# A change to a kernel

A Trainium2 kernel in raw Bass. Each change is traced through the code before it is run; then its result is given, and at the end why.

## The inputs

From the reference program:

~~~python
kernel_name = 'mk_flamingo_gated_d4_seqx_r4_766c80'
~~~

The reference program's inputs, by name, type and shape:

~~~text
x: float32 [4, 512, 512]
ctx_1024: float32 [4, 512, 256]
fside_BxSx2_0: float32 [4, 512, 2]
g_xattn: float32 [4]
g_ffn: float32 [4]
L0_xattn_Wq: float32 [512, 512]
L0_xattn_bq: float32 [512]
L0_xattn_Wk: float32 [256, 512]
L0_xattn_bk: float32 [512]
L0_xattn_Wv: float32 [256, 512]
L0_xattn_bv: float32 [512]
L0_xattn_Wkv_dca: float32 [256, 1024]
L0_xattn_bkv_dca: float32 [1024]
L0_xattn_qn_w: float32 [32]
L0_xattn_qn_b: float32 [32]
L0_xattn_kn_w: float32 [32]
L0_xattn_kn_b: float32 [32]
L0_xattn_kn_dca_w: float32 [32]
L0_xattn_kn_dca_b: float32 [32]
L0_xattn_Wo: float32 [512, 512]
L0_xattn_bo: float32 [512]
L0_ffn_up_weight: float32 [2048, 512]
L0_ffn_down_weight: float32 [512, 2048]
L0_ffn_up_scale: float32 [2048]
L0_ffn_down_scale: float32 [512]
L0_ffn_output_scale: float32 [1]
L1_xattn_Wq: float32 [128, 256]
L1_xattn_bq: float32 [128]
L1_xattn_Wk: float32 [128, 256]
L1_xattn_bk: float32 [128]
L1_ffn_weight: int8 [512, 512]
L1_ffn_w_scale: float32 [512, 1]
L1_ffn_bias: float32 [512]
L2_xattn_in_proj_w: float32 [512, 256]
L2_xattn_conv_w: float32 [512, 4]
L2_xattn_conv_b: float32 [512]
L2_xattn_x_proj_w: float32 [48, 512]
L2_xattn_dt_proj_w: float32 [512, 16]
L2_xattn_dt_proj_b: float32 [512]
L2_xattn_A_log: float32 [512, 16]
L2_xattn_D: float32 [512]
L2_ffn_gate_w: float32 [8, 512]
L2_ffn_w_gate: float32 [8, 512, 352]
L2_ffn_w_up: float32 [8, 512, 352]
L2_ffn_w_down: float32 [8, 352, 512]
L3_xattn_Wq: float32 [512, 512]
L3_xattn_Wkv: float32 [256, 1024]
L3_xattn_Wout: float32 [512, 512]
L3_xattn_bout: float32 [512]
L3_ffn_Wsh_up: float32 [2, 512, 256]
L3_ffn_Wsh_down: float32 [2, 256, 512]
L3_ffn_Wrt_up: float32 [16, 512, 256]
L3_ffn_Wrt_down: float32 [16, 256, 512]
L3_ffn_W_router: float32 [512, 16]
~~~

## The kernel

This version passes the check below. Parts that the changes do not touch are left out, as marked.

~~~python
from contextlib import ExitStack
import numpy as np
import concourse.bass as bass
from concourse import mybir
F32 = mybir.dt.float32
F16 = mybir.dt.float16
I8 = mybir.dt.int8
I32 = mybir.dt.int32
U32 = mybir.dt.uint32
ACT = mybir.ActivationFunctionType
ALU = mybir.AluOpType
AX = mybir.AxisListType
P = 128
B, S, D, C = 4, 512, 512, 256
T = B * S
NT = T // P
TPB = S // P
# ... lines 18 to 24 left out
    def __init__(self, engine, sem, base=0):
        self.engine, self.sem, self.base, self.n = engine, sem, base, 0
# ... lines 27 to 30 left out
class Env:
# ... lines 32 to 34 left out
    def sem(self, name):
        self.names += 1
        handle = self.live.enter_context(self.nc.semaphore(f"{name}_{self.names}"))
        self.sems.append(handle)
        return handle
# ... lines 40 to 59 left out
def tiles_of(nc, ctx, tag):
    def sb(name, shape, dt=F32):
        return ctx.enter_context(nc.sbuf_tensor(f"{tag}_{name}", shape, dt))
    def ps(name, shape, dt=F32):
        return ctx.enter_context(nc.psum_tensor(f"{tag}_{name}", shape, dt))
# ... lines 65 to 69 left out
def setup_block(nc, env):
# ... lines 71 to 79 left out
    with ExitStack() as ctx:
# ... lines 81 to 104 left out
        def _(act):
# ... lines 106 to 108 left out
            nc.scalar.activation(env.ctx_hi[:], ctx32[:], ACT.Copy, scale=SC).then_inc(hi_done, 1)
# ... lines 110 to 121 left out
        last = nc.vector.bn_aggr(out=agg[:, t, :], in_=env.stats[:, t, :])
# ... lines 123 to 125 left out
def norm_block(nc, env, y_hi, y_lo, rows=None, fresh=False):
    NY = 4
    with ExitStack() as ctx:
        env.count += 1
        sb, ps = tiles_of(nc, ctx, f"ln{env.count}")
# ... lines 131 to 139 left out
        def _(sp):
            if rows is not None:
                for t in range(NT):
                    sp.wait_ge(y_ready, t + 1)
                    sp.dma_start(rows[t * P:(t + 1) * P, :], y[:, t % NY, :]).then_inc(row_out[t % NY], 16)
# ... lines 145 to 195 left out
def router_block(nc, env, y_hi, y_lo, w_router, n_exp, coef, routing, th, down_scale, renorm, shared):
    gates, slot, step_expert, step_token = routing
    NS = step_expert.shape[1]
    with ExitStack() as ctx:
        env.count += 1
        sb, ps = tiles_of(nc, ctx, f"rt{env.count}")
        sem = env.sem
# ... lines 203 to 209 left out
        both, tri, ones = sb("both", [P, NT, n_exp], F16), sb("tri", [P, P], F16), sb("ones", [P, P], F16)
        before, where = sb("before", [P, NT, n_exp]), sb("where", [P, NT, n_exp])
# ... lines 212 to 233 left out
        def _(pool):
# ... lines 235 to 238 left out
            nc.gpsimd.memset(ones[:], 1.0).then_inc(tri_done, 1)
# ... lines 240 to 244 left out
        def _(act):
            act.wait_ge(w_in, 16)
            nc.scalar.activation(w_hi[:], w32[:], ACT.Copy, scale=SW).then_inc(hi_done, 1)
# ... lines 248 to 350 left out
def experts_block(nc, env, y_hi, y_lo, w_up, w_down, kind, n_exp, inner, coef):
# ... lines 352 to 359 left out
    with ExitStack() as ctx:
        env.count += 1
        sb, ps = tiles_of(nc, ctx, f"ex{env.count}")
# ... lines 363 to 422 left out
        def _(act):
            def split_hi(e, w, reuse):
# ... lines 425 to 428 left out
                for s, d in zip(src, dst):
                    if binary:
                        nc.scalar.activation(d, s, ACT.Sign).then_inc(w_hi, 1)
                    else:
                        nc.scalar.activation(d, s, ACT.Copy, scale=SW).then_inc(w_hi, 1)
# ... lines 434 to 591 left out
def routed_block(nc, env, rows, slots_out, w_up, w_down, kind, inner, routing, final):
# ... lines 593 to 604 left out
    with ExitStack() as ctx:
        env.count += 1
        sb, ps = tiles_of(nc, ctx, f"mo{env.count}")
# ... lines 608 to 620 left out
        sem = env.sem
# ... lines 622 to 761 left out
        def _(act):
            def y_high(s, w, reuse):
# ... lines 764 to 766 left out
                nc.scalar.activation(y16[0][:, w, :, :], pT[:], ACT.Copy,
                                     scale=SY).then_inc(yh_done, 1)
            def up_high(s, w, j, reuse):
# ... lines 770 to 772 left out
                nc.scalar.activation(up16[0][:, w, j, :, :], up32[:, w, j, :, :], ACT.Copy, scale=SW).then_inc(up_hi, 1)
            def down_high(s, w, reuse):
# ... lines 775 to 777 left out
                for a, b in zip(down_pieces(dn16[0], w), down_pieces(dn32, w)):
                    nc.scalar.activation(a, b, ACT.Copy, scale=SW).then_inc(dn_hi, 1)
            def chunk(s, w, c, first, early):
# ... lines 781 to 791 left out
                nc.scalar.activation(mid16[0][0:n, w, c, :], mid[0:n, q, :], ACT.Copy, scale=smid).then_inc(hi_done, 1)
            def results(s, w):
                act.wait_ge(stored[w], 8 * turns(s, w))
                for h in range(HS):
                    act.wait_ge(dn_done, HS * s + h + 1)
                    nc.scalar.activation(o32[:, w, h, :], po[h][:], ACT.Copy).then_inc(o_done, 1)
# ... lines 798 to 814 left out
            for t in range(NT):
                act.wait_ge(back_in[t % NBK], 32 * (t // NBK + 1))
                nc.scalar.activation(back[:, t % NBK, 0, :], back[:, t % NBK, 0, :], ACT.Copy, scale=gates[:, t, 0:1]
# ... lines 818 to 871 left out
def layer_ffn(nc, env, index):
    ins = env.ins
    with ExitStack() as ctx:
# ... lines 875 to 877 left out
        rows = nc.dram_tensor(f"normalised{index}", (T, D), F32, kind="Internal").ap()
        norm_block(nc, env, y_hi, y_lo, rows, fresh=index == 2)
# ... lines 880 to 883 left out
        def keep(name, shape, dt):
            return ctx.enter_context(nc.sbuf_tensor(f"{name}{env.count}", shape, dt))
# ... lines 886 to 888 left out
        slots_out = nc.dram_tensor(f"slot_results{index}", (NS * SLOTS, D), F32, kind="Internal").ap()
        router = ins["gate_w_t"] if index == 2 else ins["W_router"]
        router_block(nc, env, y_hi, y_lo, router, n_exp, coef, routing, th, 1.0 / (smid * SW), index == 2, shared)
        if index == 2:
            routed_block(nc, env, rows, slots_out, [ins["w_gate"], ins["w_up"]], ins["w_down"], "silu", 352, routing, False)
        else:
            experts_block(nc, env, y_hi, y_lo, [ins["exp_up"]], ins["exp_down"], "gelu", shared, 256, coef)
            routed_block(nc, env, rows, slots_out, [ins["exp_up"]], ins["exp_down"], "gelu", 256, routing, True)
def attention_weights_block(nc, env, w, rope):
    H, HD = (32, 16) if rope else (16, 32)
# ... lines 899 to 904 left out
    with ExitStack() as ctx:
# ... lines 906 to 909 left out
        rows = sb("rows", [w["nb"], D])
# ... lines 911 to 913 left out
        sem = env.sem
# ... lines 915 to 927 left out
        def _(sp):
            for key, name, kk in jobs:
                sp.dma_start(stage[key][:], ins[name].rearrange("(k p) n -> p k n", p=P)).then_inc(w_in[key], 16)
            for i, name in enumerate(w["bias"]):
                sp.dma_start(rows[i:i + 1, :], ins[name].rearrange("(a n) -> a n", a=1)).then_inc(rows_in, 16)
# ... lines 933 to 948 left out
        def _(pool):
# ... lines 950 to 974 left out
            if not rope:
# ... lines 976 to 982 left out
                for i, src in enumerate((env.ctx_hi, env.ctx_lo)):
                    v = src[:].rearrange("p k (b s) -> p k b s", s=S)
                    for k in range(KC):
                        g.tensor_copy(w["cm"][:, i, k, :, 0:TAIL], v[:, k, :, S - P:S - P + TAIL])
                        last = g.tensor_copy(w["cd"][:, i, k, :, TAIL:P], v[:, k, :, S - P + TAIL:S])
# ... lines 988 to 996 left out
        def _(act):
            def high(key):
# ... lines 999 to 1002 left out
                nc.scalar.activation(w[key][0][:], stage[key][:], ACT.Copy, scale=SW).then_inc(hi_done[key], 1)
            high("v")
            act.wait_ge(bias_ready, 1)
            nc.scalar.activation(rhi[:], rows[:], ACT.Copy, scale=SW).then_inc(bias_hi, 1)
# ... lines 1007 to 1019 left out
        def _(dve):
# ... lines 1021 to 1024 left out
            if not rope:
                r3 = rows[0:3, :].rearrange("p (h d) -> p h d", d=HD)
# ... lines 1027 to 1049 left out
            v.scalar_tensor_tensor(out=rlo[:], in0=rows[:], scalar=SW, in1=rhi[:], op0=ALU.mult,
                                   op1=ALU.subtract).then_inc(bias_lo, 1)
            dve.wait_ge(root_done, 1)
            ch.link(v.reciprocal(rstd[:], rstd[:]))
# ... lines 1054 to 1102 left out
        last = nc.tensor.matmul(out, row, bias, start=(n == 0), stop=(n == total - 1))
# ... lines 1104 to 1110 left out
def attention_project_block(nc, env, w, rope):
    H, HD = (32, 16) if rope else (16, 32)
    SK = 2048 // H
    NCH = 2048 // P
    with ExitStack() as ctx:
        env.count += 1
        sb, ps = tiles_of(nc, ctx, f"ap{env.count}")
# ... lines 1118 to 1124 left out
        pt = ps("t", [P, KD, P])
        pk, pq, pv = ps("k", [P, 2, D]), ps("q", [P, 2, D]), ps("v", [P, D])
        pst = ps("st", [P, 2, D])[:].bitcast(F16).rearrange("p b (c q) -> p (b c) q", q=P)
        stk, stq = w["stk"], w["stq"]
        slot, before, used = [], [], {}
        for t in range(NT):
            s = 2 if not rope and t % TPB == TPB - 1 else t % 2
            slot.append(s)
            before.append(used.get(s))
            used[s] = t
        sem = env.sem
# ... lines 1136 to 1269 left out
        def _(act):
            def square(done, out, mm, src, t, scale):
                act.wait_ge(mm, t + 1)
                if t:
                    act.wait_ge(ssk_done if src is pk else ssq_done, t)
                nc.scalar.activation(out[:, 0, :], src[:, t % 2, :], ACT.Square, scale=scale).then_inc(done, 1)
            def roots(done, ss, sums, t, eps, scale):
                act.wait_ge(sums, t + 1)
                nc.scalar.activation(ss[:], ss[:], ACT.Sqrt, bias=eps[:, :], scale=1.0 / (HD * scale * scale)
                                     ).then_inc(done, 1)
            def high_k(t):
                act.wait_ge(k_fin, t + 1)
                if before[t] is not None:
# ... lines 1283 to 1285 left out
                nc.scalar.activation(dst, src, ACT.Copy).then_inc(k_hi, 1)
            def high_q(t):
# ... lines 1288 to 1292 left out
                nc.scalar.activation(dst, src, ACT.Copy).then_inc(q_hi, 1)
            def copy_k(t):
# ... lines 1295 to 1297 left out
                nc.scalar.activation(kto[:, t % 2], pst, ACT.Copy).then_inc(k_ev, 1)
            def y_high(t):
# ... lines 1300 to 1302 left out
                nc.scalar.activation(y_h[:, t % 2], pt[:], ACT.Copy, scale=SY).then_inc(yh_done, 1)
            y_high(0)
            for t in range(NT):
# ... lines 1306 to 1308 left out
                else:
# ... lines 1310 to 1312 left out
                    nc.scalar.activation(vf[:, t % 2, :], pv[:], ACT.Copy, scale=1.0 / (SC * SW)).then_inc(v_read, 1)
# ... lines 1314 to 1355 left out
        def _(dve):
# ... lines 1357 to 1378 left out
            def sums(squares, done, ss, f2, t):
                dve.wait_ge(squares, t + 1)
                v.tensor_reduce(ss[:], heads(f2[:, 0, :]), AX.X, ALU.add).then_inc(done, 1)
            def scaled(rt, ss, src, f, t, read, lows):
                dve.wait_ge(rt, t + 1)
                ch.link(v.reciprocal(ss[:], ss[:]))
# ... lines 1385 to 1408 left out
            for t in range(NT):
# ... lines 1410 to 1414 left out
                else:
                    sums(sqk, ssk_done, ssk, k2, t)
                    values(t)
                    scaled(rtk, ssk, pk, kf, t, k_read, k_lo)
                    sums(sqq, ssq_done, ssq, q2, t)
# ... lines 1420 to 1429 left out
def attention_core_block(nc, env, w, rope):
    H, HD = (32, 16) if rope else (16, 32)
    VC, GH, NP = 32, 4, 2
    NG = H // GH
    MAIN = S if rope else S - 16
    SQK, SM = 64.0, 256.0
    SCALE = float(HD) ** -0.5
    NOUT = 1 if rope else 2
    NR = GH * NOUT
    PTB = 4 if rope else 6
    UPG, NMG = TPB * NP, GH * TPB
# ... lines 1441 to 1447 stand in the diff
        sb, ps = tiles_of(nc, ctx, f"ac{env.count}")
        KT, QT = w["KT"] + [sb("KT1", [P, TPB, 16, P], F16)], w["QT"] + [sb("QT1", [P, 16, S], F16)]
        if rope:
            Vc = w["Vc"]
            V = [sb(f"V{i}", [P, TPB, H, VC]) for i in range(2)]
        else:
            V = [w["Vc"][:].rearrange("p j (h d) -> p j h d", d=HD),
                 sb("Vc1", [P, TPB, D])[:].rearrange("p j (h d) -> p j h d", d=HD)]
            Vd = [w["Vdc"][:].rearrange("p (h d) -> p h d", d=HD), sb("Vdc1", [P, D])[:].rearrange("p (h d) -> p h d", d=HD)]
            ones, which = sb("ones", [P, VC]), sb("which", [P, VC])
            psum3 = sb("psum3", [P, NP, 2, S])
            tmp = sb("tmp", [P, TPB, GH, HD])
        PT = sb("PT", [P, PTB, 2, S])
        oT = sb("oT", [P, 1 if rope else 3, S])
        A = sb("A", [P, TPB, D])
        nmax, mx = sb("nmax", [P, 2, TPB, GH, NOUT]), sb("mx", [P, 2, TPB, NR], F16)
        mrow = sb("mrow", [NR, 2, S], F16)
# ... lines 1465 to 1471 stand in the diff
        v_in = [env.dma_sem("v_in0"), env.dma_sem("v_in1")]
        v_ready, row_in, a_out = sem("v_ready"), [sem("row_in0"), sem("row_in1")], sem("a_out")
# ... lines 1474 to 1479 stand in the diff
        p_added = sem("p_added")
        const_done = sem("core_consts")
        block = ctx.enter_context(nc.Block())
        def of_maximum(m):
            g, r = divmod(m, NMG)
            pair, r = divmod(r, 2 * TPB)
            j, i = divmod(r, 2)
            return g, j, 2 * pair + i
        def of_unit(n):
            g, u = divmod(n, UPG)
            return g, u // NP, u % NP
        def maxima_of(n):
            return range(AHEAD + 2 * n, min(TM, AHEAD + 2 * n + 2))
        def loads(b):
            return (b + 1) // 2 if b % 2 else b // 2
        at_rows = {g * UPG - LEAD: g for g in range(1, TG)}
        ring, use = {}, []
        for m in range(AHEAD):
            use.append(("max", m))
# ... lines 1499 to 1517 stand in the diff
        @block.sync
        def _(sp):
            whole = a_done if rope else a_sum
            for g in range(TG):
                b = g // NG
                sp.wait_ge(rows_ev, g + 1)
                for i in range(2):
# ... lines 1525 to 1528 left out
                if g % NG == 1 and b:
                    sp.wait_ge(whole, b * NG)
                    sp.dma_start(w["a_d"][b - 1], A[:]).then_inc(a_out, 16)
            sp.wait_ge(whole, B * NG)
# ... lines 1533 to 1535 left out
        def _(pool):
# ... lines 1537 to 1544 left out
            def load_values(b):
# ... lines 1546 to 1548 left out
                else:
                    g.dma_start(V[b % 2], src).then_inc(v_in[b % 2], 16)
                    g.dma_start(Vd[b % 2], w["vd_d"][b].rearrange("p (h d) -> p h d", d=HD)).then_inc(v_in[b % 2], 16)
            def spread(b):
                if b:
                    pool.wait_ge(v_in[0], 16 * b)
                if b >= 2:
                    pool.wait_ge(pv_done, (b - 1) * UB)
# ... lines 1557 to 1565 left out
            def partial_sums(G, kt):
                for p in range(NP):
                    n = G * UPG + kt * NP + p
                    pool.wait_ge(exp_done, n + 1)
                    if kt == 1:
                        if G:
                            pool.wait_ge(sum_mm, G)
                        first = PT[:, (n - NP) % PTB]
                    else:
                        pool.wait_ge(p_added, G * 2 * NP + p + 1)
                        first = psum3[:, p]
                    g.tensor_tensor(psum3[:, p], first, PT[:, n % PTB], ALU.add).then_inc(p_added, 1)
            def combine(G):
                pool.wait_ge(b_done, G + 1)
                c0 = G % NG * GH * HD
                av = A[:, :, c0:c0 + GH * HD].rearrange("p j (h d) -> p j h d", d=HD)
# ... lines 1582 to 1599 left out
            else:
                load_values(1)
                g.memset(ones[:], 0.0)
                ch.link(g.memset(which[:], 0.0))
                g.memset(ones[:, 0:1], 1.0)
                ch.link(g.tensor_copy(which[:, 0:2], w["mask"][:]))
                g.sem_inc(const_done, 1)
                output_weights()
                for G in range(TG):
                    b = G // NG
# ... lines 1610 to 1615 stand in the diff
                    partial_sums(G, 2)
                    if G:
                        combine(G - 1)
                combine(TG - 1)
# ... lines 1620 to 1631 stand in the diff
                if m % (NG * NMG) == 0 and b:
                    pe.wait_ge(kq_in[b % 2], 16 * (1 + TPB) * loads(b))
                slot, previous = ring["max", m]
                reader_of(previous)
                c, base, n = chunk(g, i)
                nc.tensor.matmul(psM[:, slot, :], QT[b % 2][base:base + n, c, j * P:(j + 1) * P], KT[b % 2][base:base + n, :, c, :],
                                 start=True, stop=True).then_inc(s_done, 1)
            def more(n):
                for m in maxima_of(n):
                    scores(m)
            def maxima_rows(g):
                pe.wait_ge(m_ready, g + 1)
                slot, previous = ring["rows", g]
                reader_of(previous)
                out = psM[:, slot, :].bitcast(F16)
# ... lines 1647 to 1649 left out
            def scores_t(n):
                if n >= TU:
                    return
                g, kt, p = of_unit(n)
                b = g // NG
                if n % UPG == 0:
                    pe.wait_ge(row_in[g % 2], 32 * (g // 2 + 1))
                if n >= 2:
                    pe.wait_ge(exp_done, n - 1)
                for i in range(2):
                    c, base, k = chunk(g, 2 * p + i)
                    last = nc.tensor.matmul(psS[:, 2 * (n % 2) + i, :], KT[b % 2][base:base + k, kt, c, :],
                                            QT[b % 2][base:base + k, c, :], start=True, stop=True)
                last.then_inc(sT_done, 1)
            def values(n):
                g, kt, _ = of_unit(n)
                b = g // NG
                if n + 1 - NP == b * UB:
                    if rope:
                        pe.wait_ge(v_ready, b + 1)
                    elif b:
                        pe.wait_ge(v_in[b % 2], 32 * loads(b))
                if kt == 0 and g:
                    pe.wait_ge(o_ev, g)
                pe.wait_ge(exp_done, n + 1)
                for m in range(n + 1 - NP, n + 1):
                    for i in range(2):
                        r = 2 * of_unit(m)[2] + i
# ... lines 1678 to 1714 stand in the diff
            for m in range(AHEAD):
                scores(m)
                if m == NMG + 3:
                    maxima_rows(0)
            scores_t(0)
            scores_t(1)
# ... lines 1721 to 1733 stand in the diff
                    maxima_rows(at_rows[n])
                if g and rope and s == 2:
                    turned(g - 1, 0)
                if g and not rope:
                    if s == 0:
                        sums(g - 1)
                    elif s < 3:
                        turned(g - 1, 2 if s == 1 else 0)
            if rope:
                turned(TG - 1, 0)
            else:
                sums(TG - 1)
                for i in (2, 0, 1):
                    turned(TG - 1, i)
        @block.scalar
        def _(act):
# ... lines 1750 to 1762 stand in the diff
                    act.wait_ge(row_in[g % 2], 32 * (g // 2))
                bank = psM[:, ring["rows", g][0], :]
                nc.scalar.activation(mrow[:, g % 2, :], bank.bitcast(F16)[0:NR, 0:S], ACT.Copy).then_inc(rows_ev, 1)
            def slot_free(n):
                g, kt, p = of_unit(n)
                act.wait_ge(pv_done, n - p + NP)
                if rope:
                    return
                if kt == TPB - 1:
                    act.wait_ge(sum_mm, g + 1)
                else:
                    act.wait_ge(p_added, g * 2 * NP + (kt == 2) * NP + p + 1)
            group_rows(0)
            for n in range(TU):
                g, u = divmod(n, UPG)
                act.wait_ge(sT_done, n + 1)
                if n >= PTB:
                    slot_free(n - PTB)
                nc.scalar.activation(PT[:, n % PTB, :, :], psS[:, 2 * (n % 2):2 * (n % 2) + 2, :], ACT.Exp,
# ... lines 1782 to 1794 stand in the diff
            v = nc.vector
            def maximum(m):
                g, j, i = of_maximum(m)
                dve.wait_ge(s_done, m + 1)
                sc = psM[:, ring["max", m][0], :]
                out = nmax[:, g % 2, j, i:i + 1, :]
                last = v.tensor_reduce(out[:, :, 0], sc[:, 0:MAIN], AX.X, ALU.max)
                if not rope:
                    last = v.tensor_reduce(out[:, :, 1], sc[:, MAIN:S], AX.X, ALU.max)
                last.then_inc(max_done, 1)
                if m == TM - 1:
                    rows(TG - 1)
                elif m % NMG == 0 and m:
                    rows(m // NMG - 1)
            def rows(g):
                dve.wait_ge(max_done, (g + 1) * NMG)
                if g >= 2:
                    dve.wait_ge(rows_T, g - 1)
                src = nmax[:, g % 2, :, :, 0].rearrange("p j (c two) -> p j c two", two=2) if rope else nmax[:, g % 2]
                v.tensor_scalar(mx[:, g % 2].rearrange("p j (two c) -> p j c two", two=2), src, -1.0 / SM, None,
                                ALU.mult).then_inc(m_ready, 1)
            def inverse(g):
# ... lines 1817 to 1825 stand in the diff
                    dve.wait_ge(ot_T, g + 1)
                    if g:
                        dve.wait_ge(a_done, g)
                    ch.link(v.reciprocal(rec[:, :, :, 0], t4[:, :, :, HD]))
                else:
                    dve.wait_ge(inv_done, g + 1)
                    dve.wait_ge(ot_T, 3 * g + 2 + i)
                    if i and g:
                        dve.wait_ge(a_sum, g)
                c0 = g % NG * GH * HD
                av = A[:, :, c0:c0 + GH * HD].rearrange("p j (h d) -> p j h d", d=HD)
# ... lines 1837 to 1858 stand in the diff
def attention_output_block(nc, env, w):
    SA = 64.0
    NA = 3
    with ExitStack() as ctx:
        env.count += 1
        sb, ps = tiles_of(nc, ctx, f"ao{env.count}")
        A = sb("A", [P, B, TPB, D])
        a16 = sb("a16", [P, NA, 2, KD, P], F16)
        pt, pw = [ps(f"t{i}", [P, KD, P]) for i in range(NA)], [ps(f"w{i}", [P, D]) for i in range(NA)]
        sem = env.sem
# ... lines 1869 to 1897 left out
        def _(act):
            for t in range(NT):
# ... lines 1900 to 1902 left out
                nc.scalar.activation(a16[:, t % NA, 0], pt[t % NA][:], ACT.Copy, scale=SA).then_inc(ah_done, 1)
# ... lines 1904 to 1921 left out
def layer_attention(nc, env, index):
    ins = env.ins
    rope = index == 3
    H, HD = (32, 16) if rope else (16, 32)
    with ExitStack() as ctx:
        env.count += 1
        def tile(name, shape, dt=F32):
            return ctx.enter_context(nc.sbuf_tensor(f"{name}_{env.count}", shape, dt))
        def scratch(name, shape, dt):
            return nc.dram_tensor(f"{name}{index}", shape, dt, kind="Internal").ap()
# ... lines 1932 to 1949 left out
        with ExitStack() as core:
            def core_tile(name, shape, dt=F32):
                return core.enter_context(nc.sbuf_tensor(f"{name}_{env.count}", shape, dt))
            w["KT"], w["QT"] = [core_tile("KT0", [P, TPB, 16, P], F16)], [core_tile("QT0", [P, 16, S], F16)]
# ... lines 1954 to 1981 left out
def layer_ffn0(nc, env):
# ... lines 1983 to 1995 left out
    with ExitStack() as ctx:
        env.count += 1
        sb, ps = tiles_of(nc, ctx, f"f0{env.count}")
# ... lines 1999 to 2009 left out
        pu = [ps(f"u{i}", [P, 512]) for i in range(NC)]
        po = [ps(f"o{i}", [P, D]) for i in range(TPB)]
        py, pz = ps("yt", [P, KD, P]), ps("zt", [P, KD, P])
        sem = env.sem
# ... lines 2014 to 2060 left out
        def _(pe):
# ... lines 2062 to 2092 left out
            def turned_in(t):
# ... lines 2094 to 2096 left out
                elif t >= 2:
# ... lines 2098 to 2101 left out
            def turned_out(t):
# ... lines 2103 to 2105 left out
                elif t:
# ... lines 2107 to 2125 left out
        def _(act):
# ... lines 2127 to 2130 left out
            def high_in(t):
# ... lines 2132 to 2135 left out
                nc.scalar.activation(y_hi[:, tb % 2, :, j * P:(j + 1) * P], in_bank(t)[:], ACT.Copy, scale=SY).then_inc(yh_done, 1)
            def high_out(t):
                act.wait_ge(zT_done, t + 1)
                nc.scalar.activation(y1_hi[:, :, t * P:(t + 1) * P], out_bank(t)[:], ACT.Copy, scale=SY).then_inc(zh_done, 1)
# ... lines 2140 to 2151 left out
            def hidden_high(s, c):
# ... lines 2153 to 2160 left out
                nc.scalar.activation(mid_h[:, s % 2, c, :], mid[:, c, :], ACT.Copy, scale=SM).then_inc(hi_done, 1)
            def tap_high(j):
                act.wait_ge(tap_ready, j + 1)
                nc.scalar.activation(tap_h[:, j, :, :], tap[:], ACT.Copy).then_inc(tap_hi, 1)
# ... lines 2165 to 2192 left out
        def _(dve):
# ... lines 2194 to 2196 left out
            ch.link(nc.vector.reciprocal(rstd[:], rstd[:]))
# ... lines 2198 to 2241 left out
            def inverse_roots(i):
                dve.wait_ge(root1_done, i + 1)
                ch.link(nc.vector.reciprocal(rstd1[:, group(i)], rstd1[:, group(i)]))
# ... lines 2245 to 2282 left out
def layer_xattn1(nc, env):
    ins = env.ins
    SQ, SAT = 64.0, 4096.0
    with ExitStack() as ctx:
        env.count += 1
        sb, ps = tiles_of(nc, ctx, f"x1{env.count}")
# ... lines 2289 to 2292 left out
        qk, qk_h, qk_l = sb("qk", [P, 2, S]), sb("qkh", [P, 2, 2, S], F16), sb("qkl", [P, 2, 2, S], F16)
        nm, tot, prob = sb("nm", [P, NPR]), sb("tot", [P, NPR]), sb("prob", [P, NPR, S])
        at_h, at_l = sb("ath", [P, 2, TPB, S], F16), sb("atl", [P, 2, TPB, S], F16)
        pq, pe_, pt, po = ps("q", [P, 2, S]), ps("e", [P, 2, S]), ps("t", [P, 2, 4, P]), ps("o", [P, 2, S])
        sem = env.sem
# ... lines 2298 to 2310 left out
        def _(pe):
            pe.wait_ge(w_done, 1)
            def projected(b):
                if b:
                    pe.wait_ge(q_ev, b)
                for i in range(2):
                    n = 0
                    for wt, c in ((w_h, env.ctx_hi), (w_h, env.ctx_lo), (w_l, env.ctx_hi)):
                        for k in range(KC):
                            last = nc.tensor.matmul(pq[:, i, :], wt[:, i, k, :], c[:, k, b * S:(b + 1) * S],
# ... lines 2321 to 2333 left out
            def turned(t):
# ... lines 2335 to 2353 left out
            for s in range(NT + LAG):
# ... lines 2355 to 2360 left out
                if 0 <= s - 1 < NT:
                    turned(s - 1)
        @block.scalar
        def _(act):
            act.wait_ge(w_in, 64)
            nc.scalar.activation(w_h[:], w32[:], ACT.Copy, scale=SW).then_inc(w_hi, 1)
            def projected(b):
# ... lines 2368 to 2377 left out
                nc.scalar.activation(qk_h[:, b % 2, :, :], qk[:], ACT.Copy, scale=SQ).then_inc(qh_done, 1)
# ... lines 2379 to 2384 left out
            def high(t):
# ... lines 2386 to 2389 left out
                nc.scalar.activation(at_h[:, b % 2, :, j * P:(j + 1) * P], pt[:, t % 2, :, :], ACT.Copy,
# ... lines 2391 to 2400 left out
        def _(dve):
# ... lines 2402 to 2410 left out
            def maximum(t):
                v = nm[:, t % NPR:t % NPR + 1]
                dve.wait_ge(e_done, t + 1)
                c.link(nc.vector.tensor_reduce(v, pe_[:, t % 2, :], AX.X, ALU.max))
                nc.vector.tensor_scalar(v, v, -1.0 / (SQ * SQ), None, ALU.mult).then_inc(m_done, 1)
            def normalise(t):
                v = tot[:, t % NPR:t % NPR + 1]
                dve.wait_ge(p_done, t + 1)
                c.link(nc.vector.reciprocal(v, v))
# ... lines 2420 to 2434 left out
            for s in range(NT + LAG + 2):
                if s < NT:
                    maximum(s)
# ... lines 2438 to 2448 left out
def layer_ffn1(nc, env):
# ... lines 2450 to 2459 left out
    u, delta, du = lasting("u", [P, B * KD, S]), lasting("delta", [P, B * KD, S]), lasting("du", [P, B * KD, S])
    bc = lasting("bc", [P, B, S], F16)
    env.ssm_tiles = (u, delta, du, bc)
    with ExitStack() as ctx:
        env.count += 1
        sb, ps = tiles_of(nc, ctx, f"f1{env.count}")
# ... lines 2466 to 2473 left out
        xp, dtw, xd = sb("xp", [P, KD, XD]), sb("dtw", [R, D]), sb("xd", [XD, S])
        t1, t2 = sb("t1", [P, KD, S]), sb("t2", [P, 2, S])
        w8 = t1[:, 0, :].bitcast(I32)
        pt = ps("t", [P, KD, P], F16)
        po = [ps(f"o{i}", [P, D]) for i in range(2)]
        pu = [ps(f"u{i}", [P, S]) for i in range(2)]
        px, pd = ps("x", [P, S]), ps("d", [P, 2, S])
        sem = env.sem
# ... lines 2482 to 2487 left out
        d_mm, d_ev, z_done, s_done, q_done, du_done = (sem(n) for n in (
            "dt_mm", "dt_ev", "exp_abs", "s_ready", "q_sq", "du_done"))
        inv_done, delta_done = sem("inverse"), sem("delta_done")
# ... lines 2491 to 2541 left out
        def _(pe):
            def convolution(m):
# ... lines 2544 to 2547 left out
                for j in range(TAPS - 1, -1, -1):
                    shift = TAPS - 1 - j
                    for ww, cc in ((tap_h, env.ctx_hi), (tap_h, env.ctx_lo), (tap_l, env.ctx_hi)):
                        for k in range(KC):
                            last = nc.tensor.matmul(pu[m % 2][:, shift:S], ww[:, j, k, c * P:(c + 1) * P],
# ... lines 2553 to 2566 left out
            def step_sizes(i):
                b, h = divmod(i, 2)
                pe.wait_ge(x_ev, b + 1)
                if i:
                    pe.wait_ge(d_ev, i)
# ... lines 2572 to 2575 left out
            def turned(t):
# ... lines 2577 to 2609 left out
        def _(act):
            act.wait_ge(cb_in, 16)
            act.wait_ge(w_in, 16)
            nc.scalar.activation(w16[:], w8.bitcast(I8).rearrange("p (k n) -> p k n", k=KD), ACT.Copy).then_inc(w_done, 1)
# ... lines 2614 to 2619 left out
            def evacuate(t):
# ... lines 2621 to 2623 left out
                nc.scalar.activation(qT[:, t % 2, :, :], pt[:], ACT.Copy).then_inc(t_ev, 1)
            def projected(b):
# ... lines 2626 to 2628 left out
                nc.scalar.activation(xd[:], px[0:XD, :], ACT.Copy).then_inc(x_ev, 1)
                nc.scalar.activation(bc[0:XD, b, :], px[0:XD, :], ACT.Copy, scale=SB).then_inc(bch, 1)
            def inverse(i):
                h = i % 2
                act.wait_ge(d_mm, i + 1)
                for c in range(2):
                    nc.scalar.activation(du[:, 2 * i + c, :], pd[:, c, :], ACT.Abs, bias=dtb[:, 2 * h + c:2 * h + c + 1])
                for c in range(2):
                    last = nc.scalar.activation(delta[:, 2 * i + c, :], pd[:, c, :], ACT.Relu,
                                                bias=dtb[:, 2 * h + c:2 * h + c + 1])
                last.then_inc(d_ev, 1)
                act.wait_ge(d_ev, i + 1)
                nc.scalar.activation(half(du, i), half(du, i), ACT.Exp, scale=-1.0).then_inc(z_done, 1)
                act.wait_ge(z_done, i + 1)
                if i >= 2:
                    act.wait_ge(delta_done, i - 1)
                nc.scalar.activation(half(t1, h), half(du, i), ACT.Ln, bias=two[:]).then_inc(inv_done, 1)
                act.wait_ge(inv_done, 2 * i + 1)
                nc.scalar.activation(half(t1, h), half(t1, h), ACT.Exp, scale=-1.0).then_inc(inv_done, 1)
# ... lines 2648 to 2672 left out
        def _(dve):
# ... lines 2674 to 2721 left out
            def ratio(i):
                z, r = half(du, i), half(t1, i % 2)
                dve.wait_ge(inv_done, 2 * i + 2)
# ... lines 2725 to 2766 left out
def ssm_scan_block(nc, env, u, delta, du, bc):
    NS, R = 16, 16
    W = 2
    NP = KD // W
    NG = B * NP
# ... lines 2772 to 2774 left out
    with ExitStack() as ctx:
        env.count += 1
        sb, ps = tiles_of(nc, ctx, f"sc{env.count}")
# ... lines 2778 to 2784 left out
        py = ps("y", [P, W, S])
        pb, pc, dA = ps("b", [P, S]), ps("c", [P, S]), ps("dA", [P, 2, W, S])
        sem = env.sem
        a_in, a_done, sel_done, own = sem("A_in"), sem("A_exp"), sem("selectors"), sem("scan_dve")
# ... lines 2789 to 2828 left out
        def _(pe):
# ... lines 2830 to 2840 left out
            def turned(gp):
# ... lines 2842 to 2856 left out
            def rows(r):
# ... lines 2858 to 2877 left out
        def _(act):
            act.wait_ge(a_in, 16)
            nc.scalar.activation(A[:], A[:], ACT.Exp).then_inc(a_done, 1)
            act.wait_ge(a_done, 2)
            act.wait_ge(cleared, 1)
            def gates(b):
                if b:
                    act.wait_ge(yg_done, b * NP)
# ... lines 2886 to 2890 left out
            for m in range(NU):
# ... lines 2892 to 2901 left out
                nc.scalar.activation(cs[:, m % 2, :], pc[:], ACT.Copy).then_inc(c_ev, 1)
# ... lines 2903 to 2910 left out
        def _(dve):
            ch = Chain(dve, own)
            nc.vector.memset(dA[:, :, :, 0:1], 0.0).then_inc(cleared, 1)
            dve.wait_ge(a_done, 1)
            nc.vector.tensor_scalar(A[:], A[:], -1.0, None, ALU.mult).then_inc(a_done, 1)
# ... lines 2916 to 2982 left out
    rope = np.arange(16).reshape(2, 4, 2).transpose(2, 0, 1).reshape(-1)
# ... lines 2984 to 3031 left out
~~~

## The check

Each version is built for the chip and then run in the instruction-level simulator with its race detector on. The run must end, and the outputs must be finite and agree with the reference within bounds. A version can fail by a data race, a semaphore race, a deadlock, NaN or inf, wrong values, a read of memory that it has not written, or a refusal by the build. The simulator fills memory that was never written with NaN and refuses most reads of bytes that still belong to an earlier tile.

## Change 1, to the kernel above

~~~diff
--- before.py
+++ after.py
@@ -1441,7 +1441,7 @@
     UB = NG * UPG
     TG, TU, TM = B * NG, B * UB, B * NG * NMG
     LEAD = 8
-    NRING = 3 if rope else 2
+    NRING = 3
     AHEAD = NMG + 2 + 2 * LEAD
     with ExitStack() as ctx:
         env.count += 1
@@ -1465,7 +1465,6 @@
         rec = sb("rec", [P, TPB, GH, NOUT])
         wo = sb("wo", [P, D])
         psS, psM, po = ps("S", [P, 4, S]), ps("M", [P, NRING, S]), ps("o", [P, S])
-        px = None if rope else ps("x", [P, S])
         sem = env.sem
         own, pown = sem("ac_dve"), sem("ac_pool")
         kq_in, wo_in = [env.dma_sem("kq_in0"), env.dma_sem("kq_in1")], env.dma_sem("wo_in")
@@ -1474,6 +1473,7 @@
         s_done, max_done, m_ready, rows_T, rows_ev = (sem("scores"), sem("maxima"), sem("max_rows"), sem("rows_T"),
                                                       sem("rows_ev"))
         sT_done, exp_done, pv_done = sem("scoresT"), sem("exp"), sem("pv")
+        dca_mm = sem("dca")
         o_ev, d_ev, sum_mm, sum_ev = sem("group_ev"), sem("dca_ev"), sem("sums"), sem("sums_ev")
         ot_T, inv_done, a_done, b_done, a_sum = (sem("group_T"), sem("inverse"), sem("attn_norm"), sem("dca_norm"),
                                                  sem("attn_sum"))
@@ -1499,19 +1499,32 @@
             if m == NMG + 3:
                 use.append(("rows", 0))
         for n in range(0, TU, 2):
-            use += [("max", m) for m in maxima_of(n)] + [("max", m) for m in maxima_of(n + 1)]
+            g, s = n // UPG, n % UPG // 2
+            if g and s == 3 and not rope:
+                use.append(("turned", g - 1, 1))
+            use += [("max", m) for m in maxima_of(n)]
+            if s == TPB - 1 and not rope:
+                use.append(("dca", g))
+            use += [("max", m) for m in maxima_of(n + 1)]
             if n in at_rows:
                 use.append(("rows", at_rows[n]))
-            if rope and n % UPG == 4 and n >= UPG:
-                use.append(("turned", n // UPG - 1))
-        if rope:
-            use.append(("turned", TG - 1))
+            if g and s == 0 and not rope:
+                use.append(("sums", g - 1))
+            if g and s == 1 and not rope:
+                use.append(("turned", g - 1, 2))
+            if g and s == 2:
+                use.append(("turned", g - 1, 0))
+        if not rope:
+            use += [("sums", TG - 1), ("turned", TG - 1, 2)]
+        use.append(("turned", TG - 1, 0))
+        if not rope:
+            use.append(("turned", TG - 1, 1))
         for i, x in enumerate(use):
             ring[x] = (i % NRING, use[i - NRING] if i >= NRING else None)
-        def turned_bank(g):
-            return psM[:, ring["turned", g][0], :] if rope else px[:]
-        def heads_of(g):
-            return turned_bank(g).rearrange("p (j h c) -> p j h c", h=GH, c=VC)
+        def bank_of(*x):
+            return psM[:, ring[x][0], :]
+        def heads_of(g, i):
+            return bank_of("turned", g, i).rearrange("p (j h c) -> p j h c", h=GH, c=VC)
         def chunk(g, i):
             h = g % NG * GH + i
             return (h // 2, 64 * (h % 2), 64) if rope else (h, 0, P)
@@ -1610,6 +1623,7 @@
                     if G % NG == 0 and b and b + 1 < B:
                         pool.wait_ge(sT_done, b * UB)
                         pool.wait_ge(pv_done, b * UB)
+                        pool.wait_ge(dca_mm, b * NG)
                         load(b + 1)
                         load_values(b + 1)
                     partial_sums(G, 1)
@@ -1620,12 +1634,21 @@
         @block.tensor
         def _(pe):
             def reader_of(x):
-                if x is not None and x[0] == "max":
-                    pe.wait_ge(max_done, x[1] + 1)
-                elif x is not None and x[0] == "rows":
-                    pe.wait_ge(rows_ev, x[1] + 1)
-                elif x is not None:
-                    pe.wait_ge(a_done, x[1] + 1)
+                if x is None:
+                    return
+                kind, g = x[:2]
+                if kind == "max":
+                    pe.wait_ge(max_done, g + 1)
+                elif kind == "rows":
+                    pe.wait_ge(rows_ev, g + 1)
+                elif kind == "dca":
+                    pe.wait_ge(d_ev, g + 1)
+                elif kind == "sums":
+                    pe.wait_ge(sum_ev, g + 1)
+                elif x[2] == 2:
+                    pe.wait_ge(inv_done, g + 1)
+                else:
+                    pe.wait_ge(b_done if x[2] else a_done, g + 1)
             def scores(m):
                 g, j, i = of_maximum(m)
                 b = g // NG
@@ -1678,37 +1701,38 @@
                         last = nc.tensor.matmul(po[r * VC:(r + 1) * VC, :], V[b % 2][:, kt, g % NG * GH + r, :],
                                                 PT[:, m % PTB, i, :], start=(kt == 0), stop=(kt == TPB - 1))
                 if not rope and kt == TPB - 1:
-                    if g:
-                        pe.wait_ge(b_done, g)
+                    reader_of(ring["dca", g][1])
+                    last.then_inc(pv_done, NP)
                     for m in range(n + 1 - NP, n + 1):
                         for i in range(2):
                             r = 2 * of_unit(m)[2] + i
-                            last = nc.tensor.matmul(px[r * VC:(r + 1) * VC, :], Vd[b % 2][:, g % NG * GH + r, :],
+                            last = nc.tensor.matmul(bank_of("dca", g)[r * VC:(r + 1) * VC, :],
+                                                    Vd[b % 2][:, g % NG * GH + r, :],
                                                     PT[:, m % PTB, i, :], start=True, stop=True)
-                last.then_inc(pv_done, NP)
+                    last.then_inc(dca_mm, 1)
+                else:
+                    last.then_inc(pv_done, NP)
             def sums(g):
                 if g == 0:
                     pe.wait_ge(const_done, 1)
-                pe.wait_ge(d_ev, g + 1)
+                reader_of(ring["sums", g][1])
                 pe.wait_ge(p_added, (g + 1) * 2 * NP)
                 for r in range(GH):
-                    nc.tensor.matmul(px[r * VC:(r + 1) * VC, :], ones[:], psum3[:, r // 2, r % 2, :], start=True, stop=False)
+                    nc.tensor.matmul(bank_of("sums", g)[r * VC:(r + 1) * VC, :], ones[:], psum3[:, r // 2, r % 2, :], start=True, stop=False)
                 for r in range(GH):
                     n = g * UPG + (TPB - 1) * NP + r // 2
-                    last = nc.tensor.matmul(px[r * VC:(r + 1) * VC, :], which[:], PT[:, n % PTB, r % 2, :], start=False,
-                                            stop=True)
+                    last = nc.tensor.matmul(bank_of("sums", g)[r * VC:(r + 1) * VC, :], which[:], PT[:, n % PTB, r % 2, :],
+                                            start=False, stop=True)
                 last.then_inc(sum_mm, 1)
             def turned(g, i):
-                if rope:
-                    reader_of(ring["turned", g][1])
-                    pe.wait_ge(o_ev, g + 1)
-                elif i == 2:
+                reader_of(ring["turned", g, i][1])
+                if i == 2:
                     pe.wait_ge(sum_ev, g + 1)
                 elif i == 0:
-                    pe.wait_ge(inv_done, g + 1)
+                    pe.wait_ge(o_ev, g + 1)
                 else:
-                    pe.wait_ge(a_done, g + 1)
-                bank = turned_bank(g)
+                    pe.wait_ge(d_ev, g + 1)
+                bank = bank_of("turned", g, i)
                 for j in range(TPB):
                     last = nc.tensor.transpose(bank[:, j * P:(j + 1) * P], oT[:, i, j * P:(j + 1) * P], env.id32[:])
                 last.then_inc(ot_T, 1)
@@ -1721,13 +1745,10 @@
             for n in range(0, TU, 2):
                 g, s = n // UPG, n % UPG // 2
                 scores_t(n + 2)
-                if not rope:
-                    scores_t(n + 3)
                 if g and s == 3 and not rope:
                     turned(g - 1, 1)
                 more(n)
-                if rope:
-                    scores_t(n + 3)
+                scores_t(n + 3)
                 values(n + 1)
                 more(n + 1)
                 if n in at_rows:
@@ -1750,13 +1771,8 @@
             def group_out(g):
                 act.wait_ge(pv_done, (g + 1) * UPG)
                 if g:
-                    act.wait_ge(ot_T, g if rope else 3 * g)
+                    act.wait_ge(ot_T, g if rope else 3 * g - 1)
                 nc.scalar.activation(oT[:, 0, :], po[:], ACT.Copy).then_inc(o_ev, 1)
-                if not rope:
-                    nc.scalar.activation(oT[:, 1, :], px[:], ACT.Copy).then_inc(d_ev, 1)
-            def sums_out(g):
-                act.wait_ge(sum_mm, g + 1)
-                nc.scalar.activation(oT[:, 2, :], px[:], ACT.Copy).then_inc(sum_ev, 1)
             def group_rows(g):
                 act.wait_ge(rows_T, g + 1)
                 if g >= 2:
@@ -1782,13 +1798,9 @@
                                      scale=SCALE / (SQK * SQK)).then_inc(exp_done, 1)
                 if u == 1 and g:
                     group_out(g - 1)
-                if u == 3 and g and not rope:
-                    sums_out(g - 1)
                 if n - 3 in at_rows:
                     group_rows(at_rows[n - 3])
             group_out(TG - 1)
-            if not rope:
-                sums_out(TG - 1)
         @block.vector
         def _(dve):
             ch = Chain(dve, own)
@@ -1817,9 +1829,9 @@
                 dve.wait_ge(ot_T, 3 * g + 1)
                 if g:
                     dve.wait_ge(b_done, g)
-                v.reciprocal(rec[:], heads_of(g)[:, :, :, 0:NOUT]).then_inc(inv_done, 1)
+                v.reciprocal(rec[:], heads_of(g, 2)[:, :, :, 0:NOUT]).then_inc(inv_done, 1)
             def normed(g, i):
-                b, t4 = g // NG, heads_of(g)
+                b, t4 = g // NG, heads_of(g, i)
                 if g % NG == 0 and b and i == 0:
                     dve.wait_ge(a_out, 16 * b)
                 if rope:
@@ -1837,22 +1849,38 @@
                 spread = rec[:, :, :, i:i + 1].to_broadcast([P, TPB, GH, HD])
                 v.tensor_tensor(tmp[:] if i else av, t4[:, :, :, 0:HD], spread, ALU.mult
                                 ).then_inc(b_done if i else a_done, 1)
+            def dca_out(g):
+                dve.wait_ge(dca_mm, g + 1)
+                if g:
+                    dve.wait_ge(ot_T, 3 * g)
+                v.tensor_copy(oT[:, 1, :], bank_of("dca", g)).then_inc(d_ev, 1)
+            def sums_out(g):
+                dve.wait_ge(sum_mm, g + 1)
+                if g:
+                    dve.wait_ge(ot_T, 3 * g - 2)
+                v.tensor_copy(oT[:, 2, :], bank_of("sums", g)).then_inc(sum_ev, 1)
             for m in range(AHEAD):
                 maximum(m)
             for n in range(0, TU, 2):
                 g, s = n // UPG, n % UPG // 2
                 if g and s == 3 and not rope:
                     normed(g - 1, 1)
-                for k in (n, n + 1):
-                    for m in maxima_of(k):
-                        maximum(m)
+                for m in maxima_of(n):
+                    maximum(m)
+                if s == TPB - 1 and not rope:
+                    dca_out(g)
+                for m in maxima_of(n + 1):
+                    maximum(m)
+                if g and s == 0 and not rope:
+                    sums_out(g - 1)
+                if g and s == 1 and not rope:
+                    inverse(g - 1)
                 if g and s == 2:
                     normed(g - 1, 0)
-                if g and s == 1 and not rope:
-                    inverse(g - 1)
             if rope:
                 normed(TG - 1, 0)
             else:
+                sums_out(TG - 1)
                 inverse(TG - 1)
                 for i in range(2):
                     normed(TG - 1, i)
~~~

### Trace

1. Hunks in order.
- NRING becomes 3 in both modes. The `px` bank goes, so psM is [P,3,S].
- New semaphore `dca_mm`.
- `use` gains "dca", "sums", "turned" 2/0/1 entries. `bank_of` and `heads_of(g, i)` replace `turned_bank`.
- Pool waits `dca_mm` before the reload.
- `reader_of` gets one case per kind.
- `values`, `sums` and `turned` write psM slots. `pv_done` now precedes the dca matmuls.
- `scores_t(n + 3)` follows `more(n)` in both modes.
- ACT loses two evacuations; its ot_T wait is 3g-1.
- DVE gains `dca_out` and `sums_out`; `inverse` moves before `normed(.,0)`.

2. PSUM. psS has 4 banks, psM 3, po 1, which makes 8, as before (4+2+1+1). One [P,S] fp32 slot is 2 KiB, one bank. It fits.

3. Constants for non-rope: NP=2, UPG=8, NMG=16, NG=4, UB=32, TG=16, TU=128, TM=256, AHEAD=34, PTB=6. `at_rows` holds n=0,8,...,112, so rows(g+1) falls at s=0 of group g.

4. Does the PE touch the ring in the order of `use`? PE per step: turned(g-1,1) at s=3, more(n), values(n+1) with dca at s=3, more(n+1), rows, then sums (s=0), turned 2 (s=1), turned 0 (s=2). The list appends T1, max n, dca, max n+1, rows, sums, T2, T0. Tail of both: S(15), T2, T0, T1. They match. Rope: the only extra entry is ("turned", g-1, 0) at s=2 and g≥1, equal to the old n%8==4, n>=8, plus the tail. `reader_of` sends it to a_done, as before.

5. Does each slot wait cover its only reader? "dca" is read by dca_out (d_ev), "sums" by sums_out (sum_ev), T2 by `heads_of(g, 2)` in inverse (inv_done), T0 by normed 0 (a_done), T1 by normed 1 (b_done), rows by ACT (rows_ev). All thresholds are g+1, with one increment per g. No two engines meet in a bank.

6. Middle group g, cycles between engines. Ring: s0 M0 M1 M2 M3 R(g+1) S(g-1); s1 M M M M T2; s2 M M M M T0; s3 T1 M M D(g) M M.
- S needs M2's maximum. The second M of s1 needs R, that is rows_ev of g+1. ACT runs group_rows after exp(8g+3), whose scores_t(8g+3) was issued at s0. Its slot_free(8g-3) needs pv_done 8g-2 and partial_sums(g-1,2), both earlier. It closes.
- The third M of s1 needs sum_ev g. DVE runs sums_out(g-1) at the end of s0; it needs sum_mm g, already issued.
- The third M of s2 needs inv_done g. DVE inverse comes at the end of s1, after T2.
- At s3 the second M needs T0's a_done g, from DVE at the end of s2. D(g) needs T1's b_done g: DVE normed(g-1,1) opens s3 and waits ot_T 3g, issued by T1 before more(n), and a_sum g-1, which Pool makes in iteration g-1.
- The first M of the next group needs d_ev g+1. dca_out(g) sits between the two maxima pairs of DVE, behind maxima whose scores precede D. It closes.

7. First trips. Group 0: rows(0) after m=19; m=22 waits rows_ev 1, and ACT starts with group_rows(0). D(0)'s predecessor is the last maximum of s2. `if g` removes waits for zero or less. Good.

8. Last trips. Maxima end at n=110 (m=254,255). Then the ring runs D(13), R(15), S(13), T2(13), T0(13), T1(13), D(14), S(14), T2(14), T0(14), T1(14), D(15), S(15), T2, T0, T1. Predecessors: T2(13)→D(13); T0(13)→R(15), rows_ev 16 after exp(115), whose scores were issued at n=112; D(14)→T2(13), inv_done 14; S(14)→T0(13); T2(14)→T1(13), b_done 14 from DVE at n=118; S(15)→T0(14); T2(15)→T1(14); T0(15)→D(15); T1(15)→S(15). Each reader stands earlier in DVE or ACT order, so there is no cycle.

9. oT counts. ot_T rises in order 2, 0, 1: after group g it is 3g+1, 3g+2, 3g+3. oT[:,0] was last read by turned(g-1,0), count 3g-1: `3 * g - 1` is exact. oT[:,1]: 3g, matches. oT[:,2]: 3g-2, matches. Readers wait o_ev, d_ev and sum_ev, each on the writing instruction. inverse (3g+1) and normed (3g+2+i) also agree.

10. pv_done now fires before dca reads PT and Vd. May exp overwrite PT early? For kt=3 slots, `act.wait_ge(sum_mm, g + 1)` stands, and sums(g) follows the dca matmuls on the PE; the Trainium skill says matmuls complete in program order. Vd reload: Pool at G=4 waits `dca_mm` 4, covering group 3. It can be met: D(3) needs b_done 3, which needs a_sum 2 from Pool G=2. po is read on pv_done, whose increment is on the last po matmul.

11. turned(g,1) no longer waits a_done. Is A still ordered for Pool's combine, which waits b_done? normed(g,0) and normed(g,1) are both DVE instructions in that order, and the Trainium skill gives VectorE a strict FIFO queue. The passing non-rope `maximum` likewise puts one increment on the second of two reduces. Completion of a later DVE instruction must then stand for the earlier one; lines 1582 on are left out, so this is the softest edge. `rec` stays guarded: inverse waits b_done g. tmp stays guarded by a_sum.

12. Accumulation in sums: `ones` start=True and `which` start=False, per 32-partition quadrant, with no other PE write to the bank between them. Dca fills all four quadrants with start=True. The f16 row transpose lies in an unshared slot. Seeds and flags are unchanged.

13. Operands: the new tensor_copy reads fp32 PSUM and writes fp32 SBUF on VectorE, with one PSUM input; legal. scores_t(n+3) waits exp_done n+2, which is exp(n+1), scored in the prior step. SP's A store for b=1 at g=5 waits a_sum 4, from combine(3) in Pool G=4; normed(4,0) waits it at group 5, s=2. No cycle. Left-out lines could still name `px`, but the printed diff rewrites all its visible uses.

14. Weighing: ring order, thresholds, buffer reuse and the tail all close. The riskiest new access is dca_out/sums_out in a shared ring slot, closed by `reader_of` with d_ev and sum_ev; next is A under b_done alone, held by DVE order. The forecast is a pass.

Verdict before the run: it passes the check (chance of passing: 87 in 100).

### Result

The version passed the check. It also gave the right result on a Trainium2 chip.

## Why change 1 passed

A near version failed with a data race:

~~~text
RaceCondition: Single-core race (core 0)
WRITE(Vdc_1) without proper synchronization with prior op READ(Vdc_1) which is PE instruction #1385, but this WRITE is only synchronized with PE instructions through #1384. The current op is SDMA packets on SWDGE queue 0 (qPoolDynamic) engines 0,1,2,3,4,5,6,7,8,9,10,11,12,13,14,15 (#17 on engine 0).
Prior Instruction I-3486 :  PE Matmult wait:S[dca_norm_97]>=3 out=[dt.float32@ac4_M_set+1024:[[1536, 32], [1, 512]]] in=[dt.float32@ac4_PT_set:[[6144, 128], [1, 512]], dt.float32@Vdc_1_set+384:[[512, 128], [1, 32]]] start_tensor_calc=True stop_tensor_calc=True tile_size=(128, 32) tile_position=(0, 0) 
[cut]
~~~

From that version to this one:

~~~diff
--- before.py
+++ after.py
@@ -1624,4 +1624,5 @@
                         pool.wait_ge(sT_done, b * UB)
                         pool.wait_ge(pv_done, b * UB)
+                        pool.wait_ge(dca_mm, b * NG)
                         load(b + 1)
                         load_values(b + 1)
~~~

The change moves `last.then_inc(pv_done, NP)` ahead of the four matmuls per group that read `Vd`. `pv_done` therefore no longer covers those reads. Pool reloads `Vd[(b + 1) % 2]` through `load_values(b + 1)`, so the reload needs its own wait. `pool.wait_ge(dca_mm, b * NG)` supplies it: at G=4 it demands 4, and `last.then_inc(dca_mm, 1)` follows the last `Vd` matmul of each group.

The near version lacks only that wait, and its message names the pair. The read has `Vdc_1_set+384`, which is (3·4+0)·32, so group 3, r=0. Its PT offset is 0, from m=30 and 30 % 6. Its output +1024 is slot 2 of the three-slot `psM`, and its wait is `dca_norm` >= 3, the `b_done` of slot predecessor T1(2). The write is the SWDGE reload into `Vdc`, at b=1 (it loads batch 2). Pool was synchronized through #1384, likely the last `po` matmul, which carries `pv_done` 32; #1385 is the first read beyond it.

Before the change, `pv_done` sat after these matmuls and protected the same reload. The deciding rule comes from the code and the message: a semaphore covers only work up to the instruction that raises it. The new wait can be met, since group 3's matmuls need `a_sum` 2, made by Pool at G=2.

The trace in hindsight. The forecast was right. Step 10 decided it: it asked what `pv_done` stopped covering, found the `dca_mm` wait, and showed that it can be met. Steps 6, 8 and 9 recount correctly.

Step 12 is false in "lies in an unshared slot". `ring[x] = (i % NRING, ...)` rotates every kind through three slots: rows(0) has index 20, slot 2, as does maximum 2. `reader_of(previous)` protects it.

Step 11 rested partly on left-out lines and took queue order on VectorE for completion. The pass shows that the checker accepts the order of `A` here; which edge it used is not shown. Step 13 left possible unseen uses of `px` open; the build and pass settle that.

To carry over. When a semaphore increment is moved ahead of some matmuls, list each operand those matmuls read, here `Vd` as well as `PT`, and check that every later overwrite waits on a semaphore raised after them.
